# A change to a kernel

A Trainium2 kernel in raw Bass. Each change is traced through the code before it is run; then its result is given, and at the end why.

## The inputs

The reference program's inputs, by name, type and shape:

~~~text
x: float32 [6250, 256]
src: int32 [200000]
dst: int32 [200000]
edge_attr_3: float32 [200000, 3]
L0_gnn_W: float32 [256, 256]
L0_gnn_a_src: float32 [8, 32]
L0_gnn_a_dst: float32 [8, 32]
L0_gnn_edge_W: float32 [256, 3]
L0_gnn_edge_b: float32 [256]
L0_gnn_bias: float32 [256]
L0_ffn_Wr: float32 [256, 8]
L0_ffn_br: float32 [8]
L0_ffn_W1: float32 [8, 256, 512]
L0_ffn_b1: float32 [8, 512]
L0_ffn_W2: float32 [8, 512, 256]
L0_ffn_b2: float32 [8, 256]
L0_ffn_gamma: float32 [256]
L0_ffn_beta: float32 [256]
~~~

## The kernel

This version passes the check below. Parts that the changes do not touch are left out, as marked.

~~~python
from contextlib import ExitStack
import concourse.bass as bass
from concourse import mybir
F32, BF16, I32, U32 = mybir.dt.float32, mybir.dt.bfloat16, mybir.dt.int32, mybir.dt.uint32
ALU, ACT, AX = mybir.AluOpType, mybir.ActivationFunctionType, mybir.AxisListType
P = 128
N, E = 6250, 200000
D, H, HD = 256, 8, 32
EF = 3
FF, NX, TOPK = 512, 8, 2
LN_EPS = 1e-5
CAPACITY = float(-(-N * 5 // (4 * NX)))
BIG = 1e30
ALL_ONES = -1
TILES = -(-N // P)
NT = TILES + TILES % 2
LASTROWS = N - (TILES - 1) * P
NODE_RING = 4
X_PIECES = 4
W = 4
SLOTS = P * W
Q = 16 // W
PAIRS = W // 2
EPP = -(-E // P)
# ... lines 25 to 28 left out
GROUPS = -(-BLOCKS // P)
UNIT = 256
# ... lines 31 to 34 left out
ROW = D + H
TABROW = D + 2 * H
DUMMY = TILES * P
SCRATCH = DUMMY
REC = 2 + EF + 1
SRC_BITS, MOD_BITS, WAY_BITS = 13, 7, 8
# ... lines 41 to 44 left out
KA = 3 * EF
KE = 3 * (KA + 1)
ITEMS = 2 * BLOCKS
ITILES = -(-ITEMS // P)
# ... lines 49 to 56 left out
def merge_moments(nc, dve, stats, halves, moments, made, rows=(0, NT), before=0):
# ... lines 58 to 62 left out
    dve.wait_ge(made, 6 * before + 3)
    nc.vector.tensor_scalar(moments[:, r, 0], halves[:, 0, r], 0.5, None, ALU.mult)
    nc.vector.scalar_tensor_tensor(halves[:, 3, r], halves[:, 1, r], 0.25, halves[:, 1, r], ALU.mult, ALU.mult).then_inc(made, 1)
    dve.wait_ge(made, 6 * before + 4)
# ... lines 67 to 69 left out
class Scope(ExitStack):
    def __init__(self, nc):
        super().__init__()
        self.nc = nc
    def sb(self, name, shape, dt=F32):
        return self.enter_context(self.nc.sbuf_tensor(name, shape, dt))
    def ps(self, name, shape, dt=F32):
# ... lines 77 to 85 stand in the diff
    block = bass.ds(b0, n) if not isinstance(b0, int) else slice(b0, b0 + n)
    nc.sync.dma_start(scr["block_attr"].rearrange("c (b s) -> b c s", s=SLOTS)[block, :, :], parts[0:n, :, :]).then_inc(stored, 16)
class Chain:
    def __init__(self, engine, sem, first=0):
        self.engine, self.sem, self.first, self.n = engine, sem, first, 0
    def link(self, ins):
        self.n += 1
        ins.then_inc(self.sem, 1)
    def wait(self):
        if self.n:
            self.engine.wait_ge(self.sem, self.first + self.n)
def by_unit(v):
    return v.rearrange("p (u s) -> p u s", u=HALVES)
def move_words(nc, x, j, held, to, moved):
    way = 1 << j
    x.wait()
    x.link(nc.vector.tensor_scalar(moved, held, 31 - WAY_AT - j, 31, ALU.logical_shift_left, ALU.arith_shift_right))
    x.wait()
    x.link(nc.vector.scalar_tensor_tensor(to, moved, ALL_ONES, held, ALU.bitwise_xor, ALU.bitwise_and))
    x.wait()
    x.link(nc.vector.copy_predicated(by_unit(to)[:, :, way:], by_unit(moved)[:, :, 0:UNIT - way], by_unit(held)[:, :, 0:UNIT - way]))
def move_attrs(nc, x, j, attrs, moved):
    way = 1 << j
    for f in range(EF):
        v = by_unit(attrs[:, f, :])
        ins = nc.vector.copy_predicated(v[:, :, way:][:, :, ::-1], by_unit(moved)[:, :, 0:UNIT - way][:, :, ::-1],
                                        v[:, :, 0:UNIT - way][:, :, ::-1])
# ... lines 113 to 122 stand in the diff
    x.link(nc.vector.tensor_scalar(near, near, base_mod, None, ALU.subtract))
    x.wait()
    x.link(nc.vector.tensor_scalar(near, near, P - 1, None, ALU.bitwise_and))
# ... lines 126 to 132 stand in the diff
    x.wait()
    x.link(nc.vector.tensor_scalar(flags[:, 1:P], new[:, 1:P], -BIG, None, ALU.mult))
def part_attrs(nc, x, i, attrs, parts):
    of = parts[:, EF * i:EF * (i + 1), :]
    x.wait()
    if i < 2:
        x.link(nc.vector.tensor_copy(of, attrs))
        x.wait()
# ... lines 141 to 143 left out
def prologue(nc, a, scr, keep):
    with Scope(nc) as m:
# ... lines 146 to 150 left out
        rec = m.sb("rec", [P, EPP, REC])
# ... lines 152 to 163 left out
        run_f = m.sb("run_f", [P, GROUPS * HALVES])
        run_i = m.sb("run_i", [P, GROUPS * HALVES], I32)
        slot_at = m.sb("slot_at", [P, HALVES, UNIT])
        row_at, base = keep["row_at"], keep["base"]
# ... lines 168 to 174 stand in the diff
        dummy = m.sb("no_node", [1, TABROW])
        ones = m.sb("ones", [P, P])
        zero = m.sb("zero", [P, ROW])
        stats = m.sb("stats", [P, NT, 6])
# ... lines 179 to 203 left out
        turned, moved = (work[:, 1, i * SLOTS:(i + 1) * SLOTS].bitcast(I32) for i in range(2))
        small = {n: work[:, 1, 2 * SLOTS + i * P:2 * SLOTS + (i + 1) * P] for i, n in enumerate(("near", "ok", "place", "new"))}
# ... lines 206 to 209 left out
        words = rec[:, :, :].rearrange("p e w -> p (e w)")
# ... lines 211 to 214 left out
        rec_i = rec[:, :, :].bitcast(I32)
# ... lines 216 to 230 left out
        block = m.enter_context(nc.Block())
# ... lines 232 to 244 left out
        def _(sp):
# ... lines 246 to 248 left out
            for p0, p1 in ((1, most + 1), (most + 1, whole)):
                before = bass.AP(ids.tensor, p0 * EPP - 1, [[EPP, p1 - p0], [1, EPP + 1]])
# ... lines 251 to 253 left out
            for p0, p1 in ((0, most), (most, whole)):
                sp.dma_start(src_i[p0:p1, :], a["src"][p0 * EPP:p1 * EPP].rearrange("(p e) -> p e", e=EPP)).then_inc(s["src_loaded"], 16)
            sp.dma_start(src_i[whole:P, 0:rest], a["src"][whole * EPP:E].rearrange("(p e) -> p e", p=1)).then_inc(s["src_loaded"], 16)
            for p0, p1 in ((0, most), (most, whole)):
                sp.dma_start(attr[p0:p1, :], flat[p0 * EPP * EF:p1 * EPP * EF].rearrange("(p e) -> p e", p=p1 - p0)).then_inc(s["attr_loaded"], 16)
            sp.dma_start(attr[whole:P, 0:rest * EF], flat[whole * EPP * EF:E * EF].rearrange("(p e) -> p e", p=1)).then_inc(s["attr_loaded"], 16)
# ... lines 260 to 264 left out
            sp.dma_start(bias[:, :], a["gnn_bias"].partition_broadcast(P)).then_inc(s["bias_loaded"], 16)
# ... lines 266 to 268 left out
            sp.dma_start(scr["records"][P * EPP:P * EPP + UNIT, :].rearrange("(p e) w -> p (e w)", p=P), rec_pad[:, :]).then_inc(s["rec_stored"], 16)
            sp.wait_ge(s["attr_copied"], 1)
            sp.wait_ge(s["rec_filled"], 3)
            sp.dma_start(scr["records"][0:P * EPP, :].rearrange("(p e) w -> p (e w)", p=P), words).then_inc(s["rec_stored"], 16)
            sp.wait_ge(s["dummy_made"], 4)
            sp.dma_start(scr["sums"][OUTSCR:SUM_ROWS, :].rearrange("(t p) n -> p t n", p=P),
                         zero[:, :].unsqueeze(1).broadcast_to([P, ITILES, ROW])).then_inc(s["dummy_stored"], 16)
            sp.dma_start(scr["rows"][DUMMY:DUMMY + 1, :], dummy[:, :]).then_inc(s["dummy_stored"], 16)
            def store(t, b, rows=slice(0, P)):
                sp.wait_ge(s["rows_made"], t + 1)
                to = block_of(scr["rows"].rearrange("(t p) n -> t p n", p=P), t)
                sp.dma_start(to[rows, :], out_rows[rows, b, :]).then_inc(s_stored[b], 16)
            node_loop(nc.sync, lambda: None, lambda t, b, turn: store(t, b), NT - 1)
            store(NT - 1, (NT - 1) % NODE_RING, slice(1, P))
# ... lines 283 to 289 stand in the diff
            sp.dma_start(scr["bases"].rearrange("(g p) -> p g", p=P), base_int[:, :], allow_slow_non_contiguous=True).then_inc(s["base_stored"], 16)
# ... lines 291 to 297 stand in the diff
            nc.gpsimd.iota(npos, pattern=[[-1, EPP]], base=0, channel_multiplier=-EPP,
                           allow_small_or_imprecise_dtypes=True).then_inc(s["consts_made"], 1)
            nc.gpsimd.memset(x_all[:, TILES - 1:NT, :], 0.0).then_inc(s["zeros_made"], 1)
            nc.gpsimd.memset(keep["ident"][:, :], 0.0).then_inc(s["ident_made"], 1)
# ... lines 302 to 371 left out
        def _(pe):
# ... lines 373 to 387 left out
                nc.tensor.transpose(p_last, col[:, EPP - 1:EPP], keep["ident"][:, :]).then_inc(s["last_up"], 1)
                pe.wait_ge(s["table"], made + 1)
                nc.tensor.transpose(p_carry, carry_row[0:1, n, 0:P], keep["ident"][0:1, 0:1]).then_inc(s["last_down"], 1)
# ... lines 391 to 399 left out
                    last = nc.tensor.transpose(p_xT[b][:, i, :], xn[:, b, i * P:(i + 1) * P], keep["ident"][:, :])
# ... lines 401 to 408 left out
            def first():
# ... lines 410 to 418 left out
        def _(act):
# ... lines 420 to 455 left out
            def first():
# ... lines 457 to 473 left out
        def _(dve):
# ... lines 475 to 495 left out
            def link(ins):
                count[0] += 1
                ins.then_inc(s["table"], 1)
                dve.wait_ge(s["table"], count[0])
# ... lines 500 to 526 left out
                nc.vector.tensor_scalar(corner[:, i, :], keep["ident"][:, :], slot[:, i * SUB:i * SUB + 1], None, ALU.mult).then_inc(s["corner_made"], 1)
# ... lines 528 to 607 left out
            nc.vector.tensor_copy(keep["item"][:, :, 0], base[:, :]).then_inc(s["based"], 1)
# ... lines 609 to 611 left out
            x.wait()
            nc.vector.memset(firsts[:, 0, 0:1], 0.0).then_inc(s["rows_out"], 1)
            for i in range(3):
                part_attrs(nc, x, i, planes[:, 1:, :], parts)
            x.wait()
            nc.vector.memset(firsts[:, 0, 1:2], 0.0).then_inc(s["attr_made"], 1)
            for g in range(1, GROUPS):
                make_words(x, g, keep["planes"].bitcast(I32)[:, g - 1, 0, :])
            x.wait()
# ... lines 621 to 623 left out
RING = 2
class Step:
    def __init__(self, s):
        self.s = s
    def of(self, i, u):
        self.par = u
        self.turn = i
        return self
    def next(self):
        return Step(self.s + 1).of(self.turn + (1 if self.par else 0), 1 - self.par)
    def prev(self):
# ... lines 635 to 657 stand in the diff
        dots = m.sb("dots", [P, RING, Q, W, H])
        raw = m.sb("raw", [P, Q, W, H])
        full = m.sb("full", [P, Q, W, H])
        score = m.sb("score", [P, Q, W, H])
        row_top = m.sb("row_top", [P, Q, H])
# ... lines 663 to 665 left out
        weighted = m.sb("weighted", [P, Q, W, ROW])
        sums = m.sb("sums", [P, RING, Q, ROW])
# ... lines 668 to 671 left out
        item, last_ok = keep["item"], keep["last_ok"]
        item_to = m.sb("item_to", [P, GROUPS])
        item_i = m.sb("item_i", [P, GROUPS, 2], I32)
        last_new = m.sb("last_new", [P, GROUPS])
        lane = m.sb("lane", [P, 1])
# ... lines 677 to 686 stand in the diff
        p_turn = m.ps("p_turn", [P, 512])
        p_sum = [m.ps(f"p_sum{i}", [P, 512]) for i in range(2)]
        p_near = p_pick[:, 0:TABROW]
        p_rowT, p_back = p_turn[0:Q * H, 0:P], p_turn[:, 2 * P:2 * P + Q * H]
# ... lines 691 to 697 stand in the diff
        s_win = [m.sem(f"s_win_loaded{i}") for i in range(RING)]
# ... lines 699 to 705 stand in the diff
            for k in range(STEPS - 2):
                body(straight(k))
            last()
        assert STEPS % RING == 0 and Q == 4
        turn = P // Q
        rest = STEPS - RING - 2 - (GROUPS - 1) * turn
        assert rest > 2 and turn % RING == 0
        def base_of(engine, q, b):
            col = keep["base_i"][0:1, q.s * Q + b:q.s * Q + b + 1] if isinstance(q.s, int) else keep["base_i"][0:1, bass.ds(q.s * Q + b, 1)]
# ... lines 715 to 729 stand in the diff
                cols = scr["block_attr"].rearrange("c (n e) -> n c e", e=Q * SLOTS)
                v = block_of(cols, q.s)
                for j in range(3):
                    sp.dma_start(attrT[KA * j:KA * (j + 1), q.par, :, :].rearrange("c q e -> c (q e)"), v).then_inc(s_attr[q.par], 16)
            def load_flags(q):
                if q.since(RING):
                    sp.wait_ge(s["tops"], q.prev().s)
                rows = scr["block_flags"].rearrange("(n q) h r -> n (q h) r", q=Q)
# ... lines 738 to 747 stand in the diff
                    if b == 0 and q.since(RING):
                        sp.wait_ge(s["picked"], Q * q.prev().s)
                    sp.dma_start(win[:, q.par, b, :], scr["rows"][bass.ds(node, P), :]).then_inc(s_win[q.par], 16)
            def store(q):
                sp.wait_ge(s["sums"], Q * q.s + Q)
# ... lines 753 to 762 stand in the diff
                if q.since(1):
                    store(q.prev())
# ... lines 765 to 771 stand in the diff
                sp.wait_ge(s["items_made"], 3)
                for name, tile in (("items", item), ("item_of", item_i)):
                    sp.dma_start(scr[name].rearrange("(g p) e -> p g e", p=P), tile[:, :, :]).then_inc(s["items_stored"], 16)
            def items_in():
                sp.wait_ge(s["items_stored"], 32)
# ... lines 777 to 790 left out
            for k in range(RING):
                load(straight(k))
            for k in range(RING):
                body(straight(k))
# ... lines 795 to 801 stand in the diff
            for k in range(RING + (GROUPS - 1) * turn, STEPS - 2):
                body(straight(k))
                if k == ITEMS_AT:
                    items_out()
                if k == ITEMS_AT + 2:
                    items_in()
            last()
# ... lines 809 to 817 stand in the diff
                    if b or q.since(1):
                        pool.wait_ge(s["near"], Q * q.s + b)
# ... lines 820 to 826 stand in the diff
                    gather(straight(k))
                early_steps = -(-(ITILES - 1) * P // (2 * Q) // RING) * RING
                assert early_steps <= STEPS - 2 * RING
# ... lines 830 to 832 left out
                for t in range(ITILES - 1):
                    pool.indirect_dma_start(keep["parts"][:, t, :], None, scr["sums"][0:early_steps * Q * P, :],
                                            bass.IndirectOffsetOnAxis(ap=keep["item_of"][:, t:t + 1], axis=0)).then_inc(keep["pool_dma"]["parts"], 16)
            steps(gather, last)
        @block.tensor
        def _(pe):
            def front(q, b):
                n = q.s * Q + b
                some = b or q.since(1)
                if b == 0:
                    pe.wait_ge(s_attr[q.par], 48 * (q.turn + 1))
# ... lines 844 to 851 left out
                if some:
                    pe.wait_ge(s["near"], n)
                if b == 0:
                    pe.wait_ge(s["hotT"], q.s + 1)
                    pe.wait_ge(s_win[q.par], 16 * Q * (q.turn + 1))
                nc.tensor.matmul(p_near, hotT[:, q.par, b, :], win[:, q.par, b, :], start=True, stop=True).then_inc(s["picked"], 1)
            def turn_rows(q):
                pe.wait_ge(s["row_top"], q.s + 1)
                if q.since(1):
                    pe.wait_ge(s["below"], q.s)
                nc.tensor.transpose(p_rowT, row_top[:, :, :].rearrange("p q h -> p (q h)"), keep["ident"][:, :]).then_inc(s["rowT"], 1)
            def turn_back(q):
                pe.wait_ge(s["tops"], q.s + 1)
                nc.tensor.sem_inc(s["waited_by_pe"], 1)
                nc.tensor.transpose(p_back, tops[:, q.par, :], keep["ident"][0:Q * H, 0:Q * H]).then_inc(s["back"], 1)
            def add_up(q, b):
                n = q.s * Q + b
                pe.wait_ge(s["hot"], n + 1)
                pe.wait_ge(s["weighted"], n + 1)
                if b == 0:
                    pe.wait_ge(s["own_weight"], q.s + 1)
                if b > 1 or q.since(1):
                    pe.wait_ge(s["sums"], n - 1)
# ... lines 875 to 883 stand in the diff
                    add_up(before, 2)
                turn_back(q)
                if ahead:
# ... lines 887 to 894 left out
                add_up(q, 1)
            def last():
                body(straight(STEPS - 2), 1)
# ... lines 898 to 903 stand in the diff
            steps(body, last)
        @block.scalar
# ... lines 906 to 928 stand in the diff
                if q.since(RING):
                    before = q.prev()
                    act.wait_ge(s["full"], before.s)
                    act.wait_ge(s["prod"], PAIRS * (Q * (before.s - 1) + b + 1))
                nc.scalar.copy(near[:, q.par, b, :], p_near).then_inc(s["near"], 1)
            def weights(q):
                act.wait_ge(s["below"], q.s + 1)
                if q.since(1):
                    act.wait_ge(s["summed"], Q * q.s)
                of = below[:, :, :, :].rearrange("p q k h -> p (q k) h")
                nc.scalar.activation(p_weight.rearrange("p q k h -> p (q k) h"), of, ACT.Exp).then_inc(s["weight"], 1)
                nc.scalar.activation(weighted[:, :, :, D:ROW].rearrange("p q k h -> p (q k) h"), of, ACT.Exp).then_inc(s["own_weight"], 1)
            def keep_tops(q):
                act.wait_ge(s["tops"], q.s + 1)
                to = keep["tops"][:, q.s, :] if isinstance(q.s, int) else keep["tops"][:, bass.ds(q.s, 1), :].rearrange("p o e -> p (o e)")
                nc.scalar.copy(to, tops[:, q.par, 0:P:P - 1]).then_inc(s["tops_kept"], 1)
            def move_sums(q, b):
                n = q.s * Q + b
                act.wait_ge(s["summed"], n + 1)
                if q.since(RING):
                    act.wait_ge(s_stored[q.par], 16 * q.turn)
                nc.scalar.copy(sums[:, q.par, b, :], p_sum[b % 2][:, 0:ROW]).then_inc(s["sums"], 1)
            def body(q, ahead=2):
                n, before = q.next(), q.prev()
# ... lines 953 to 988 left out
        def _(dve):
# ... lines 990 to 1015 left out
                nc.vector.tensor_reduce(row_top[:, :, :], score[:, :, :, :].rearrange("p q k h -> p q h k"), AX.X, ALU.max).then_inc(s["row_top"], 1)
# ... lines 1017 to 1041 left out
            def body(q, ahead=True):
                n, before = q.next(), q.prev()
# ... lines 1044 to 1060 left out
            def prepare_merge():
                row, col = keep["item_row"], keep["item_col"]
                pairs = row[:, 0:ITEMS].rearrange("p (b e) -> p b e", e=2)
                even_i, own, gain, flags, to = keep["even_i"], keep["own"], keep["gain"], keep["chain_flags"], keep["to"]
# ... lines 1065 to 1071 left out
                nc.vector.memset(flags[:, :], -BIG).then_inc(s["merge"], 1)
                dve.wait_ge(s["merge"], 4)
                nc.vector.tensor_tensor(gain[:, 1:BLOCKS], pairs[0:1, 0:BLOCKS - 1, 0], pairs[0:1, 1:BLOCKS, 0], ALU.subtract).then_inc(s["merge"], 1)
                nc.vector.tensor_scalar(even_i[:, :], even_i[:, :], 1, None, ALU.bitwise_and).then_inc(s["merge"], 1)
                nc.vector.tensor_tensor(ends[:, :], col[:, :], keep["item_next"][:, :], ALU.not_equal).then_inc(s["merge"], 1)
                nc.vector.tensor_tensor(away[:, :], keep["item_of"][:, :], own[:, :], ALU.subtract).then_inc(s["merge"], 1)
                nc.vector.tensor_tensor(flags[:, 1:ITEMS], row[0:H, 1:ITEMS], row[0:H, 0:ITEMS - 1], ALU.not_equal).then_inc(s["merge"], 1)
                nc.vector.tensor_tensor(keep["twice"][:, :], pairs[0:H, :, 1], pairs[0:H, :, 0], ALU.is_equal).then_inc(s["merge"], 1)
                ends_of = row[:, 0:(ITILES - 1) * P].rearrange("p (t q) -> p t q", q=P)[:, :, P - 1]
                last_node = ends_of[0:ITILES - 1, :]
                nc.vector.tensor_tensor(own_end[:, :], last_node, keep["ident"][0:ITILES - 1, 0:ITILES - 1], ALU.mult).then_inc(s["merge"], 1)
                for t in range(ITILES - 1):
                    nc.vector.tensor_tensor(keep["at_end"][:, t, t:t + 1], col[:, t:t + 1], ends_of[:, t:t + 1], ALU.is_equal).then_inc(s["merge"], 1)
                n = 11 + ITILES - 1
                dve.wait_ge(s["merge"], n)
                nc.vector.tensor_scalar(gain[:, 1:BLOCKS], gain[:, 1:BLOCKS], float(Q), 1.0, ALU.mult, ALU.add).then_inc(s["merge"], 1)
                nc.vector.tensor_copy(even[:, :], even_i[:, :]).then_inc(s["merge"], 1)
                nc.vector.tensor_scalar(flags[:, 1:ITEMS], flags[:, 1:ITEMS], -BIG, None, ALU.mult).then_inc(s["merge"], 1)
                nc.vector.tensor_reduce(last_of[:, :], own_end[:, :], AX.X, ALU.add).then_inc(s["merge"], 1)
                for t in range(ITILES):
                    rows = P if t < ITILES - 1 else ITEMS - t * P
                    nc.vector.tensor_scalar(keep["together"][0:rows, t, :], row[0:rows, t * P:(t + 1) * P], col[0:rows, t:t + 1], None, ALU.is_equal).then_inc(s["merge"], 1)
                dve.wait_ge(s["merge"], n + 4 + ITILES)
                nc.vector.tensor_scalar(ends[:, :], ends[:, :], even[:, 0:1], None, ALU.mult).then_inc(s["merge"], 1)
                nc.vector.scalar_tensor_tensor(keep["goes_on"][:, :, :], row[0:ITILES - 1, :].rearrange("o (t p) -> o t p", p=P), last_of[:, 0:1],
                                               spread(keep["later"][:, :], P), ALU.is_equal, ALU.mult).then_inc(s["merge"], 1)
                nc.vector.tensor_scalar(gain[:, Q:BLOCKS:Q], gain[:, Q:BLOCKS:Q], float(Q * (P - 1)), None, ALU.add).then_inc(s["merge"], 1)
                dve.wait_ge(s["merge"], n + 5 + ITILES)
                nc.vector.tensor_tensor(away[:, :], away[:, :], ends[:, :], ALU.mult).then_inc(s["merge"], 1)
# ... lines 1101 to 1106 stand in the diff
                if k == 0:
                    x.n, x.first = 0, i * EXPANDED
                if k < 2 * WAY_BITS:
                    held, to = (words, turned[:, :]) if k // 2 % 2 == 0 else (turned[:, :], words)
                    if k % 2 == 0:
                        move_words(nc, x, WAY_BITS - 1 - k // 2, held, to, moved[:, :])
                    else:
# ... lines 1114 to 1120 stand in the diff
                elif k == 2 * WAY_BITS + 1:
                    part_attrs(nc, x, 0, attrs, parts)
                elif k == 2 * WAY_BITS + 2:
                    part_attrs(nc, x, 1, attrs, parts)
                    part_attrs(nc, x, 2, attrs, parts)
# ... lines 1126 to 1131 stand in the diff
                y.link(nc.vector.tensor_scalar(keep["lane_i"][:, :], keep["lane_i"][:, :], Q - 1, None, ALU.bitwise_and))
                y.wait()
                y.link(nc.vector.tensor_copy(lane[:, :], keep["lane_i"][:, :]))
                y.wait()
                y.link(nc.vector.scalar_tensor_tensor(sum_row_at[:, :], lane[:, 0:1].broadcast_to([P, GROUPS]), 1.0 - P, keep["row_at"][:, :],
                                                      ALU.mult, ALU.add))
                y.wait()
                nc.vector.tensor_copy(item_i[:, :, 0], sum_row_at[:, :]).then_inc(s["items_made"], 1)
                y.link(nc.vector.tensor_tensor(last_new[:, :], item[:, :, 1], item[:, :, 0], ALU.not_equal))
                y.link(nc.vector.tensor_tensor(item_to[:, :], item[:, :, 1], item[:, :, 0], ALU.subtract))
                y.wait()
                y.link(nc.vector.tensor_tensor(last_new[:, :], last_new[:, :], last_ok[:, :], ALU.mult))
                y.wait()
                y.link(nc.vector.tensor_tensor(item_to[:, :], item_to[:, :], last_new[:, :], ALU.mult))
                y.link(nc.vector.tensor_tensor(item[:, :, 1], item[:, :, 1], keep["block_f"][:, :], ALU.add))
                y.wait()
                y.link(nc.vector.scalar_tensor_tensor(item_to[:, :], item_to[:, :], float(Q), sum_row_at[:, :], ALU.mult, ALU.add))
                y.link(nc.vector.tensor_tensor(item[:, :, 1], item[:, :, 1], last_ok[:, :], ALU.mult))
                y.wait()
                nc.vector.tensor_copy(item_i[:, :, 1], item_to[:, :]).then_inc(s["items_made"], 1)
                nc.vector.tensor_tensor(item[:, :, 1], item[:, :, 1], keep["block_f"][:, :], ALU.subtract).then_inc(s["items_made"], 1)
            def last():
# ... lines 1154 to 1156 left out
                for b in range(2, Q):
                    weigh(straight(STEPS - 1), b)
            nc.vector.memset(attrT[:, :, :, :], 1.0).then_inc(s["ones_set"], 1)
            nc.vector.memset(flags[:, :, :], 0.0).then_inc(s["ones_set"], 1)
# ... lines 1161 to 1166 stand in the diff
                body(straight(k))
            for i in range(GROUPS - 1):
                for u in range(turn):
                    body(straight(RING + i * turn + u))
# ... lines 1171 to 1176 left out
def merge_blocks(nc, scr, keep):
    with Scope(nc) as m:
# ... lines 1179 to 1181 left out
        scale = m.sb("item_scale", [H, ITEMS])
# ... lines 1183 to 1203 left out
        rows = lambda t: P if t < ITILES - 1 else last_n
        blocks_in = lambda g: min(P, BLOCKS - g * P)
        block = m.enter_context(nc.Block())
# ... lines 1207 to 1222 left out
        def _(dve):
# ... lines 1224 to 1229 left out
                nc.vector.tensor_scalar(in_row[0:n, g, :], keep["node_at"][0:n, :], keep["base_mod"][0:n, g:g + 1], gains[0:n, g:g + 1],
                                        ALU.is_equal, ALU.mult).then_inc(s["hots"], 1)
            dve.wait_ge(s["tops_in"], 16 * Q)
            odd = flat.rearrange("h (b e) -> h b e", e=2)[:, :, 1]
            flags = keep["chain_flags"]
# ... lines 1235 to 1244 left out
            nc.vector.tensor_tensor_scan(past[:, :], sum_row[:, :], keep["before"][:, 0:1].broadcast_to([NT, P]), 0.0, ALU.add, ALU.add).then_inc(s["past"], 1)
# ... lines 1246 to 1282 left out
                nc.tensor.transpose(p_scales[0:n, t, :], scale[:, t * P:t * P + n], keep["ident"][0:H, 0:H]).then_inc(s["turned"], 1)
# ... lines 1284 to 1299 left out
                    nc.tensor.matmul(p_past[:, P:P + 1], keep["before"][:, :], past[:, P - 1:P], start=True, stop=True).then_inc(s["carry"], 1)
                if t == 3:
                    pe.wait_ge(s["at_made"], 1)
                    nc.tensor.transpose(p_at[:, :], sum_row[:, :], keep["ident"][0:NT, 0:NT]).then_inc(s["at_up"], 1)
EXP_AT = (3, 17, 24)
INDEX_AT = 22
def epilogue(nc, a, scr, keep, out):
# ... lines 1307 to 1313 left out
    with Scope(nc) as m:
# ... lines 1315 to 1355 left out
        block = m.enter_context(nc.Block())
# ... lines 1357 to 1379 left out
        def _(pool):
# ... lines 1381 to 1386 left out
            for g, (t0, t1) in enumerate(firsts):
                for t in range(t0, min(t1, TILES)):
                    rows = P if t < TILES - 1 else LASTROWS
# ... lines 1390 to 1403 left out
        def _(pe):
            def turn(t, b):
                rows = P if t < TILES - 1 else LASTROWS
# ... lines 1407 to 1410 left out
                    last = nc.tensor.transpose(p_T[b][:, i, :], moe[:, t, i * P:(i + 1) * P], keep["ident"][:, :])
# ... lines 1412 to 1457 left out
        def _(act):
# ... lines 1459 to 1492 left out
            def gelu(j, b, cols=2 * P):
                for n in range(TOPK * hidden):
# ... lines 1495 to 1498 left out
                    nc.scalar.activation(act_h[:, b, n, 0:cols], p_up[n % 4][:, 0:cols], ACT.Gelu,
                                         bias=b1[:, k, f:f + 1]).then_inc(s["act_h"], 1)
# ... lines 1501 to 1558 left out
            def link(ins):
                count[0] += 1
                ins.then_inc(s["small"], 1)
                dve.wait_ge(s["small"], count[0])
# ... lines 1563 to 1579 left out
            link(nc.vector.tensor_tensor(r_["scale"][:, :], r_["q"][:, :], r_["under"][:, :], ALU.add))
# ... lines 1581 to 1647 left out
        "a_dst": "L0_gnn_a_dst", "edge_W": "L0_gnn_edge_W", "edge_b": "L0_gnn_edge_b", "gnn_bias": "L0_gnn_bias",
        "Wr": "L0_ffn_Wr", "br": "L0_ffn_br", "W1": "L0_ffn_W1", "b1": "L0_ffn_b1", "W2": "L0_ffn_W2",
        "b2": "L0_ffn_b2", "gamma": "L0_ffn_gamma", "beta": "L0_ffn_beta"}
def build(nc, a, out):
# ... lines 1652 to 1659 stand in the diff
        pool_dma = {n: m.sem("s_pool_" + n) for n in ("enc_loaded", "enc_moved", "subs", *(f"runs{g}" for g in range(GROUPS)), "parts")}
        acc_loaded = [m.sem(f"s_acc_loaded{g}") for g in range(5)]
        whole = dict(spent=[], pool_dma=pool_dma, acc_loaded=acc_loaded, sum_at=m.sb("sum_at", [P, NT], I32), ident=m.sb("ident", [P, P]), x1=m.sb("x1", [P, NT, D]))
        edge_part(nc, a, scr, whole)
        epilogue(nc, a, scr, whole, out)
def edge_part(nc, a, scr, whole):
    with Scope(nc) as m:
        keep = dict(
            whole, node_at=m.sb("node_at", [P, P]), expander=m.sb("expander", [KE, D], BF16),
            base_i=m.sb("base_i", [1, BLOCKS], I32), tops=m.sb("block_tops", [Q * H, STEPS, 2]),
            base_mod=m.sb("base_mod", [P, GROUPS]), base_tile=m.sb("base_tile", [P, GROUPS]),
            item_row=m.sb("item_row", [P, ITILES * P]), item_col=m.sb("item_col", [P, ITILES]), item_next=m.sb("item_next", [P, ITILES]),
            item_of=m.sb("item_of_in", [P, ITILES], I32), items_loaded=m.sem("s_items_loaded"),
            even_i=m.sb("item_even_i", [P, 1], I32), lane_i=m.sb("lane_i", [P, 1], I32), own=m.sb("item_own", [P, ITILES]), tile_at=m.sb("tile_at", [P, NT]),
            node_id=m.sb("node_id", [P, NT]), before=m.sb("before", [NT, NT]), later=m.sb("later", [ITILES - 1, ITILES]),
# ... lines 1675 to 1680 stand in the diff
        def over_planes(rows, n):
            at_[0] += n
            assert at_[0] <= (GROUPS - 1) * PLANES * SLOTS
            return flat[0:rows, at_[0] - n:at_[0]]
# ... lines 1685 to 1707 left out
~~~

## The check

Each version is built for the chip and then run in the instruction-level simulator with its race detector on. The run must end, and the outputs must be finite and agree with the reference within bounds. A version can fail by a data race, a semaphore race, a deadlock, NaN or inf, wrong values, a read of memory that it has not written, or a refusal by the build. The simulator fills memory that was never written with NaN and refuses most reads of bytes that still belong to an earlier tile.

## Change 1, to the kernel above

~~~diff
--- before.py
+++ after.py
@@ -77,9 +77,8 @@
         return self.enter_context(self.nc.psum_tensor(name, shape, dt))
     def sem(self, name):
         return self.enter_context(self.nc.semaphore(name))
-def store_table(nc, scr, b0, n, ro, flags, places, stored):
+def store_table(nc, scr, b0, n, flags, places, stored):
     block = bass.ds(b0, n) if not isinstance(b0, int) else slice(b0, b0 + n)
-    nc.sync.dma_start(scr["block_rows"][block, :], ro[0:n, :, :].rearrange("p r w -> p (r w)")).then_inc(stored, 16)
     nc.sync.dma_start(scr["block_flags"][block, :, :], flags[0:n, :].unsqueeze(1).broadcast_to([n, H, P])).then_inc(stored, 16)
     nc.sync.dma_start(scr["block_places"][block, :], places[0:n, :]).then_inc(stored, 16)
 def store_attrs(nc, scr, b0, n, parts, stored):
@@ -113,10 +112,12 @@
     x.link(ins)
 def make_rows_of(nc, x, words, base, base_mod, t, ro, flags, item, last_ok):
     x.wait()
-    nc.vector.tensor_scalar(ro[:, :, 0:W].bitcast(I32), words.rearrange("p (r k) -> p r k", k=W), (1 << SRC_BITS) - 1, DUMMY,
-                            ALU.bitwise_and, ALU.bitwise_xor)
+    x.link(nc.vector.tensor_scalar(ro[:, 0:W, :].bitcast(I32), words.rearrange("p (r k) -> p k r", k=W), (1 << SRC_BITS) - 1, DUMMY,
+                                   ALU.bitwise_and, ALU.bitwise_xor))
     heads = words.rearrange("p (r k) -> p r k", k=W)[:, :, 0]
     near, ok, place, new = t["near"][:, :], t["ok"][:, :], t["place"][:, :], t["new"][:, :]
+    x.wait()
+    nc.vector.tensor_copy(ro[:, 0:W, :], ro[:, 0:W, :].bitcast(I32))
     nc.vector.tensor_scalar(ok, heads, float(1 << VALID_AT), None, ALU.is_ge)
     x.link(nc.vector.tensor_scalar(near, heads, SRC_BITS, P - 1, ALU.logical_shift_right, ALU.bitwise_and))
     x.wait()
@@ -126,7 +127,7 @@
     x.wait()
     x.link(nc.vector.scalar_tensor_tensor(place, near, 1.0, ok, ALU.add, ALU.mult))
     x.wait()
-    nc.vector.tensor_scalar(ro[:, :, W], place, -1.0, 1.0, ALU.mult, ALU.add)
+    nc.vector.tensor_scalar(ro[:, W, :], place, -1.0, 1.0, ALU.mult, ALU.add)
     x.link(nc.vector.tensor_tensor(new[:, 1:P], place[:, 1:P], place[:, 0:P - 1], ALU.not_equal))
     nc.vector.tensor_copy(last_ok, ok[:, P - 1:P])
     x.link(nc.vector.tensor_tensor(item, base, place[:, P - 1:P], ALU.add))
@@ -168,7 +169,7 @@
         base_mod, base_tile = keep["base_mod"], keep["base_tile"]
         firsts = m.sb("firsts", [P, 2, GROUPS])
         row = m.sb("first_row", [P, GROUPS])
-        ro = m.sb("ro", [P, P, W + 1])
+        ro = keep["ro"]
         flags = m.sb("flags", [P, P])
         base_int = m.sb("base_int", [P, GROUPS], I32)
         bias = m.sb("bias", [P, D])
@@ -283,7 +284,7 @@
             for b in range(NODE_RING):
                 sp.wait_ge(s_stored[b], 16 * len(range(b, NT, NODE_RING)))
             sp.wait_ge(s["rows_out"], 1)
-            store_table(nc, scr, 0, P, ro, flags, small["place"], s["table_stored"])
+            store_table(nc, scr, 0, P, flags, small["place"], s["table_stored"])
             sp.wait_ge(s["attr_made"], 1)
             store_attrs(nc, scr, 0, P, parts, s["table_stored"])
             sp.wait_ge(s["base_made"], 1)
@@ -291,7 +292,7 @@
             sp.wait_ge(s["base_stored"], 16)
             sp.dma_start(keep["base_i"][:, :], scr["bases"][0:BLOCKS].rearrange("(o n) -> o n", o=1)).then_inc(s["base_loaded"], 16)
             sp.wait_ge(s["base_loaded"], 16)
-            sp.wait_ge(s["table_stored"], 64)
+            sp.wait_ge(s["table_stored"], 48)
             sp.wait_ge(s["dummy_stored"], 32)
         @block.gpsimd
         def _(pool):
@@ -635,23 +636,20 @@
         return Step(self.s - 1).of(self.turn - (0 if self.par else 1), 1 - self.par)
     def since(self, n):
         return not isinstance(self.s, int) or self.s >= n
-EXPANDED = 4 * WAY_BITS + 7 + 5
+EXPANDED = 4 * WAY_BITS + 8 + 5
 STORED_AT, LOADED_AT = 22, P // Q - RING - 2
-ROWS_RING = 4
+TURNED_AT = 2 * WAY_BITS + 3
 ITEMS_AT = RING + (GROUPS - 1) * (P // Q) + 1
 def straight(k):
     return Step(k).of(k // RING, k % RING)
 def edge_loop(nc, a, scr, keep):
     with Scope(nc) as m:
-        rec = m.sb("rec_in", [P, ROWS_RING, Q, W + 1])
-        rec_i = rec[:, :, :, :].bitcast(I32)
         attrT = m.sb("attrT", [KE, RING, Q, SLOTS], BF16)
         flags = m.sb("flags_in", [Q * H, RING, P + 1])
         win = m.sb("win", [P, RING, Q, TABROW])
         src = m.sb("src_in", [P, RING, Q, W, TABROW])
         apart = m.sb("apart", [P, P])
         hot = m.sb("hot", [P, RING, Q, P])
-        places = m.sb("places", [P, RING, Q, P])
         hotT = m.sb("hotT", [P, RING, Q, P])
         near = m.sb("near", [P, RING, Q, TABROW])
         prod = m.sb("prod", [P, W, D])
@@ -677,10 +675,13 @@
         sum_row_at = m.sb("sum_row_at", [P, GROUPS])
         turned = m.sb("l_words_turned", [P, SLOTS], I32)
         moved = m.sb("l_moved", [P, SLOTS], I32)
-        ro = m.sb("l_ro", [P, P, W + 1])
+        ro = keep["ro"]
+        row_src = m.sb("row_src", [P, 2, W, P], I32)
+        row_near = m.sb("row_near", [P, 2, P])
         head_flags = m.sb("l_flags", [P, P])
         parts = m.sb("l_parts", [P, KA, SLOTS], BF16)
-        small = {n: m.sb("l_rows_" + n, [P, P], dt) for n, dt in (("near", I32), ("ok", F32), ("place", F32), ("new", F32))}
+        small = {n: m.sb("l_rows_" + n, [P, P], dt) for n, dt in (("near", I32), ("ok", F32), ("place", F32))}
+        small["new"] = head_flags
         last_of = m.sb("last_of", [ITILES - 1, 1])
         p_enc = [m.ps(f"p_enc{i}", [P, 2, D]) for i in range(4)]
         p_pick = m.ps("p_pick", [P, 512])
@@ -691,7 +692,6 @@
         p_weight = p_turn[:, 3 * P:3 * P + Q * W * H].rearrange("p (q k h) -> p q k h", q=Q, k=W)
         assert Q * W * H <= P
         row_of = lambda v: v.rearrange("p (q h) -> p q h", q=Q)
-        s_rec = [m.sem(f"s_rec_loaded{i}") for i in range(ROWS_RING)]
         s_attr = [m.sem(f"s_attr_loaded{i}") for i in range(RING)]
         s_flags = [m.sem(f"s_flags_loaded{i}") for i in range(RING)]
         s_places = [m.sem(f"s_places_loaded{i}") for i in range(RING)]
@@ -699,7 +699,7 @@
         s_src = [[m.sem(f"s_gathered{i}{q}") for q in range(Q)] for i in range(RING)]
         s_stored = [m.sem(f"s_sums_stored{i}") for i in range(RING)]
         names = """waited_by_pe waited_by_pool ones_set apart hot far hotT picked near enc prod dots raw full score row_top rowT run tops back below
-            weight own_weight weighted merge summed sums tops_kept moved rows_out attr_made table_stored item items_made items_stored""".split()
+            weight own_weight weighted merge summed sums tops_kept moved rows_out rows_up rows_turned attr_made table_stored item items_made items_stored""".split()
         s = {n: m.sem("l_" + n) for n in names}
         block = m.enter_context(nc.Block())
         def steps(body, last):
@@ -715,15 +715,6 @@
             return engine.value_load(col, min_val=0, max_val=SCRATCH)
         @block.sync
         def _(sp):
-            def load_rows(q):
-                if q.s >= ROWS_RING:
-                    before = straight(q.s - ROWS_RING)
-                    for b in range(Q):
-                        sp.wait_ge(s_src[before.par][b], 16 * W * (before.turn + 1))
-                    sp.wait_ge(s["hot"], Q * (before.s + 1))
-                rows = scr["block_rows"].rearrange("(n q) (r w) -> n r q w", q=Q, w=W + 1)
-                v = rows[q.s, :, :, :] if isinstance(q.s, int) else rows[bass.ds(q.s, 1), :, :, :].rearrange("o r q w -> (o r) q w")
-                sp.dma_start(rec[:, q.s % ROWS_RING, :, :], v).then_inc(s_rec[q.s % ROWS_RING], 16)
             def load_attr(q):
                 if q.since(RING):
                     sp.wait_ge(s["enc"], PAIRS * Q * (q.prev().s))
@@ -738,10 +729,10 @@
                 sp.dma_start(flags[:, q.par, 0:P], block_of(rows, q.s)).then_inc(s_flags[q.par], 16)
             def load_places(q):
                 if q.since(RING):
-                    sp.wait_ge(s["hotT"], q.prev().s)
+                    sp.wait_ge(s["picked"], Q * q.prev().s)
                 rows = scr["block_places"].rearrange("(n q) r -> n (q r)", q=Q)
                 v = rows[q.s:q.s + 1, :] if isinstance(q.s, int) else rows[bass.ds(q.s, 1), :]
-                sp.dma_start(places[:, q.par, :, :].rearrange("p q r -> p (q r)"), v.broadcast_to([P, Q * P])).then_inc(s_places[q.par], 16)
+                sp.dma_start(hotT[:, q.par, :, :].rearrange("p q r -> p (q r)"), v.broadcast_to([P, Q * P])).then_inc(s_places[q.par], 16)
             def load_windows(q):
                 for b in range(Q):
                     node = base_of(nc.sync, q, b)
@@ -753,10 +744,9 @@
                 rows = scr["sums"][0:BLOCKS * P, :].rearrange("(n p q) e -> n p (q e)", q=Q, p=P)
                 sp.dma_start(rows[q.s, :, :], sums[:, q.par, :, :].rearrange("p q e -> p (q e)")).then_inc(s_stored[q.par], 16)
             def load(q):
-                load_rows(q)
-                load_places(q)
                 load_attr(q)
                 load_windows(q)
+                load_places(q)
                 load_flags(q)
             def body(q):
                 load(q.next().next())
@@ -765,7 +755,7 @@
             def store_group(i, n):
                 b0 = i * P + P
                 sp.wait_ge(s["rows_out"], i + 1)
-                store_table(nc, scr, b0, n, ro, head_flags, small["place"], s["table_stored"])
+                store_table(nc, scr, b0, n, head_flags, small["place"], s["table_stored"])
                 sp.wait_ge(s["attr_made"], i + 1)
                 store_attrs(nc, scr, b0, n, parts, s["table_stored"])
             def items_out():
@@ -795,7 +785,7 @@
             for i in range(GROUPS - 1):
                 for u in range(turn):
                     if u == LOADED_AT:
-                        sp.wait_ge(s["table_stored"], 64 * (i + 1))
+                        sp.wait_ge(s["table_stored"], 48 * (i + 1))
                     body(straight(RING + i * turn + u))
                     if u == STORED_AT:
                         store_group(i, P)
@@ -809,9 +799,12 @@
         @block.gpsimd
         def _(pool):
             def gather(q):
-                pool.wait_ge(s_rec[q.s % ROWS_RING], 16 * (q.s // ROWS_RING + 1))
-                nc.gpsimd.sem_inc(s["waited_by_pool"], 1)
+                group, first = divmod(q.s, turn)
+                if first == 0:
+                    pool.wait_ge(s["rows_turned"], (W + 1) * (group + 1))
+                    nc.gpsimd.sem_inc(s["waited_by_pool"], 1)
                 for b in range(Q):
+                    at_block = first * Q + b
                     if q.since(RING):
                         pool.wait_ge(s["weighted"], Q * q.prev().prev().s + b + 1)
                         nc.gpsimd.sem_inc(s["waited_by_pool"], 1)
@@ -820,7 +813,7 @@
                         nc.gpsimd.sem_inc(s["waited_by_pool"], 1)
                     for k in range(W):
                         pool.indirect_dma_start(src[:, q.par, b, k, :], None, scr["rows"],
-                                                bass.IndirectOffsetOnAxis(ap=rec_i[:, q.s % ROWS_RING, b, k:k + 1], axis=0)
+                                                bass.IndirectOffsetOnAxis(ap=row_src[:, group % 2, k, at_block:at_block + 1], axis=0)
                                                 ).then_inc(s_src[q.par][b], 16)
             def last():
                 for k in (STEPS - 2, STEPS - 1):
@@ -875,9 +868,18 @@
                 for k in range(W):
                     last = nc.tensor.matmul(p_sum[b % 2][:, 0:ROW], hot[:, q.par, b, :], weighted[:, b, k, :], start=(k == 0), stop=(k == W - 1))
                 last.then_inc(s["summed"], 1)
+            def turn_table(group, k):
+                if group:
+                    pe.wait_ge(s["rows_out"], group)
+                if group or k:
+                    pe.wait_ge(s["rows_turned"], (W + 1) * group + k)
+                nc.tensor.transpose(p_turn[:, P:2 * P], ro[:, k, :], keep["ident"][:, :]).then_inc(s["rows_up"], 1)
             def body(q, ahead=2):
                 n, before = q.next(), q.prev()
                 turn_rows(q)
+                group, u = divmod(q.s - RING, turn)
+                if 0 <= group < GROUPS - 1 and 0 <= u - TURNED_AT <= W:
+                    turn_table(group + 1, u - TURNED_AT)
                 if ahead:
                     front(n, 1)
                 if q.since(1):
@@ -898,6 +900,8 @@
                 body(straight(STEPS - 1), 0)
                 for b in range(2, Q):
                     add_up(straight(STEPS - 1), b)
+            for k in range(W + 1):
+                turn_table(0, k)
             for b in range(Q):
                 front(straight(0), b)
             front(straight(1), 0)
@@ -906,23 +910,22 @@
         def _(act):
             def make_hot(q, b):
                 n = q.s * Q + b
-                if b == 0:
-                    act.wait_ge(s_rec[q.s % ROWS_RING], 16 * (q.s // ROWS_RING + 1))
+                group, at_block = divmod(n, P)
+                if at_block == 0:
+                    act.wait_ge(s["rows_turned"], (W + 1) * (group + 1))
                 if b or q.since(1):
                     act.wait_ge(s["hot"], n)
-                nc.scalar.activation(apart[:, :], keep["node_at"][:, :], ACT.Abs, bias=rec[:, q.s % ROWS_RING, b, W:W + 1]).then_inc(s["apart"], 1)
+                nc.scalar.activation(apart[:, :], keep["node_at"][:, :], ACT.Abs, bias=row_near[:, group % 2, at_block:at_block + 1]).then_inc(s["apart"], 1)
                 act.wait_ge(s["apart"], n + 1)
                 if q.since(RING):
                     act.wait_ge(s["summed"], Q * q.prev().prev().s + b + 1)
                 nc.scalar.activation(hot[:, q.par, b, :], apart[:, :], ACT.Relu, scale=-1.0, bias=1.0).then_inc(s["hot"], 1)
             def make_hotT(q):
                 act.wait_ge(s_places[q.par], 16 * (q.turn + 1))
-                of = places[:, q.par, :, :].rearrange("p q r -> p (q r)")
+                of = hotT[:, q.par, :, :].rearrange("p q r -> p (q r)")
                 nc.scalar.activation(of, of, ACT.Abs, scale=-1.0, bias=keep["after_p"][:, 0:1]).then_inc(s["far"], 1)
                 act.wait_ge(s["far"], q.s + 1)
-                if q.since(RING):
-                    act.wait_ge(s["picked"], Q * q.prev().s)
-                nc.scalar.activation(hotT[:, q.par, :, :].rearrange("p q r -> p (q r)"), of, ACT.Relu, scale=-1.0, bias=1.0).then_inc(s["hotT"], 1)
+                nc.scalar.activation(of, of, ACT.Relu, scale=-1.0, bias=1.0).then_inc(s["hotT"], 1)
             def move_near(q, b):
                 n = q.s * Q + b
                 act.wait_ge(s["picked"], n + 1)
@@ -1101,6 +1104,10 @@
                 dve.wait_ge(s["merge"], n + 8 + ITILES)
                 nc.vector.tensor_tensor(to[:, :], away[:, :], own[:, :], ALU.add).then_inc(s["merge"], 1)
                 dve.wait_ge(s["merge"], n + 9 + ITILES)
+            def keep_turned(group, k):
+                dve.wait_ge(s["rows_up"], (W + 1) * group + k + 1)
+                turned_to = row_src[:, group % 2, k, :] if k < W else row_near[:, group % 2, :]
+                nc.vector.tensor_copy(turned_to, p_turn[:, P:2 * P]).then_inc(s["rows_turned"], 1)
             def expand(i, k):
                 attrs, words = keep["planes"][:, i, 1:PLANES, :], keep["planes"][:, i, 0, :].bitcast(I32)
                 group = lambda v: v[:, i + 1:i + 2]
@@ -1114,7 +1121,7 @@
                         move_attrs(nc, x, WAY_BITS - 1 - k // 2, attrs, moved[:, :])
                 elif k == 2 * WAY_BITS:
                     if i:
-                        dve.wait_ge(s["table_stored"], 64 * i)
+                        dve.wait_ge(s["table_stored"], 48 * i)
                     make_rows_of(nc, x, words, group(keep["base"]), group(keep["base_mod"]), small, ro, head_flags, item[:, i + 1, 1:2], group(last_ok))
                     x.wait()
                     nc.vector.memset(last_new[:, 0:1], 0.0).then_inc(s["rows_out"], 1)
@@ -1126,6 +1133,8 @@
                     x.wait()
                     assert x.n == EXPANDED
                     nc.vector.memset(last_new[:, 1:2], 0.0).then_inc(s["attr_made"], 1)
+                elif 0 <= k - TURNED_AT <= W:
+                    keep_turned(i + 1, k - TURNED_AT)
             def make_items():
                 y = Chain(dve, s["item"])
                 y.link(nc.vector.tensor_scalar(item[:, :, 1], item[:, :, 1], -1.0, None, ALU.add))
@@ -1161,6 +1170,8 @@
             nc.vector.memset(head_flags[:, 0:1], -BIG)
             dve.wait_ge(s["ones_set"], 2)
             x = Chain(dve, s["moved"])
+            for k in range(W + 1):
+                keep_turned(0, k)
             for b in range(Q):
                 front(straight(0), b)
             for k in range(RING):
@@ -1652,8 +1663,7 @@
     def dram(name, shape, dt=F32):
         return nc.dram_tensor("t_" + name, shape, dt, kind="Internal").ap()
     scr = dict(rows=dram("node_rows", (NT * P, TABROW)), slots=dram("edge_slots", (P * SUBS, SUB)),
-               records=dram("edge_records", (P * EPP + UNIT, REC)), block_rows=dram("block_rows", (GROUPS * P, P * (W + 1))),
-               block_flags=dram("block_flags", (GROUPS * P, H, P)), block_places=dram("block_places", (GROUPS * P, P)), block_attr=dram("block_attr", (KA, GROUPS * P * SLOTS), BF16),
+               records=dram("edge_records", (P * EPP + UNIT, REC)), block_flags=dram("block_flags", (GROUPS * P, H, P)), block_places=dram("block_places", (GROUPS * P, P)), block_attr=dram("block_attr", (KA, GROUPS * P * SLOTS), BF16),
                bases=dram("block_bases", (GROUPS * P,), I32),
                items=dram("items", (GROUPS * P, 2)), item_of=dram("item_of", (GROUPS * P, 2), I32), sums=dram("block_sums", (SUM_ROWS, ROW)))
     with Scope(nc) as m:
@@ -1675,6 +1685,7 @@
             to=m.sb("chain_to", [P, ITILES], I32), planes=m.sb("kept_planes", [P, GROUPS - 1, PLANES, SLOTS]),
             row_at=m.sb("row_at", [P, GROUPS]), base=m.sb("base", [P, GROUPS]), block_f=m.sb("block_f", [P, GROUPS]),
             item=m.sb("item", [P, GROUPS, 2]), after_p=m.sb("after_p", [P, 1]), last_ok=m.sb("last_ok", [P, GROUPS]),
+            ro=m.sb("ro", [P, W + 1, P]),
         )
         prologue(nc, a, scr, keep)
         flat, at_ = keep["planes"][:, :, :, :].rearrange("p g f s -> p (g f s)"), [0]
~~~

### Trace

1. Hunks in order.
 - `store_table` loses the `ro` argument and one DMA.
 - `make_rows_of` writes `ro` as [block, k, row], links the integer write and adds an in-place int to float copy.
 - Prologue takes `ro` from `keep`; waits go from 64 to 48.
 - `EXPANDED` +1; `TURNED_AT` = 17; `rec_in`, `places` and `s_rec` go.
 - `row_src`, `row_near` arrive; `small["new"]` aliases `head_flags`; semaphores `rows_up`, `rows_turned` arrive.
 - Sync: `load_rows` goes, `load_places` targets `hotT` and moves after the windows.
 - Pool and ACT index `row_src` and `row_near`; `make_hotT` works in place.
 - PE gains `turn_table` into `p_turn[:, P:2 * P]`; DVE gains `keep_turned`.
 - The DRAM tensor `block_rows` goes; `keep` gains `ro`.

2. DMA counts. `store_table` now issues flags and places, `store_attrs` one more: 3 × 16 = 48. The prologue wait is 48, the loop wait `48 * (i + 1)`, the DVE wait `48 * i`. With i = 0 the store sits at u = 22 and the wait at u = 28, so the loop's first wait is 48. For i = 1 DVE waits 48 before overwriting flags and places. The counts agree.

3. Link count. `make_rows_of` previously left the first `ro` write unlinked; it is now `x.link(...)`, one more, and `EXPANDED` goes from 4·7+7+5 to 4·7+8+5 = 41. The assert `x.n == EXPANDED` matches, and `x.first = i * EXPANDED` follows.

4. The conversion. `x.wait()` stands between the integer write and `nc.vector.tensor_copy(ro[:, 0:W, :], ro[:, 0:W, :].bitcast(I32))`. Can the in-place copy damage itself in a two-port mode? Source and destination have the same addresses and 4-byte elements, so each half reads and writes only its own words. Values are at most 8191, exact in fp32 and back in int32. The copy is not linked, but `rows_out` is incremented by a later DVE memset, and the Trainium skill's VectorE queue description gives strict FIFO; the later memset also follows several `x.wait()` calls on later links. No reader on DVE touches `ro` in between.

5. Layout. Old `rec` held partition r, block q, word w. Now `ro[:, k, :]` is [block, r]; its transpose is [r, block]. `row_src[:, group % 2, k, at_block]` is partition r, word k, one block. For q.s = 33, b = 2: group 1, first 1, at_block 6, block 134 = 128 + 6. ACT: n = 134, divmod by 128 gives (1, 6). Equal. The W row holds 1 − place, which the bias used before.

6. `new` aliasing `head_flags`. `new[:, 1:P]` is written, then `flags[:, 1:P] = new[:, 1:P] * -BIG` after `x.wait()`. Same elements, in place. Column 0 keeps −BIG from `nc.vector.memset(head_flags[:, 0:1], -BIG)`. Is the previous store still reading flags? The `table_stored` wait precedes `make_rows_of`. Fine.

7. First trips of the turning. PE: (0,0) has no wait; `ro` was written in the prologue, whose scope ended. `rows_up` = 1. DVE waits 0+0+1, copies, `rows_turned` = 1. PE (0,1) waits 1. After five: `rows_up` = 5, `rows_turned` = 5. ACT `make_hot` with at_block 0 waits 5; Pool with first 0 waits 5. Neither is needed by DVE before its five copies, so no cycle.

8. Middle trip. Group 1: DVE `expand(0, 14)` makes `rows_out` = 1. PE at q.s = 2 + 17 = 19 calls `turn_table(1, 0)`: waits `rows_out` ≥ 1 and `rows_turned` ≥ 5. DVE at k = 17 falls past the `elif` cases 14, 15, 16 into `keep_turned(1, 0)`, waiting for `rows_up` ≥ 6. At q.s = 23, k = 21, `rows_turned` = 10. Pool's first use is step 32, its wait is 10; ACT likewise. PE waits only for DVE's work of earlier steps, `rows_out` and the preceding copy, so no cycle appears. Whether the omitted DVE lines call `expand` for k of 17 to 21 is not printed; the printed `elif` needs it.

9. Reuse of `ro`. The next `make_rows_of` overwrites it at the following group's k = 14. DVE itself waited for `rows_up` of all five transposes, so PE's reads have ended.

10. Reuse of `row_src`. Group 2 goes into slot 0 at steps 51 to 55; group 0 ended at step 31. DVE by then has weighted steps far past 31, which needs those gathers landed and ACT's hot matrices behind later ACT results. The waits of `weigh` are omitted, yet Pool's own `weighted` pacing keeps gathers two steps ahead at most. A 20-step gap covers `row_near` too.

11. `hotT` as DMA target. `load_places(q)` waits `picked` ≥ 4·(q.s − 1); for q.s = 2 that is 4, all matmuls of step 0, the last readers of slot 0. ACT waits `s_places`, writes Abs in place, waits `far`, writes Relu, and only then is `hotT` incremented, on which PE waits. Dropping ACT's `picked` wait is covered, since the DMA itself waited for it.

12. Does moving places behind windows close a cycle? `load_attr` waits on `enc` of step q−2 and windows on `picked` of step q−2. ACT's old `make_hotT` already needed those picks, and PE's `enc` and `picked` matmuls of step q−2 need nothing of step q. No cycle.

13. PSUM. `p_turn` holds `p_rowT` at columns 0–127, the new area at 128–255, `p_back` at 256–287 and `p_weight` at 384–511: no overlap in bytes. The new area's previous reader is covered by `rows_turned`. Suspicion: `turn_table` follows `turn_rows(q)` at once, its waits long met, while a reader of `p_rowT` may be active in the same bank, quadrant 0. The skill's PSUM page calls two engines on one bank × quadrant a collision, different columns included. The reader stands in omitted lines, so its order is not printed. In the printed code PE also issues `turn_rows(q)` before `add_up(before, 2)`, whose weighting belongs to the older step; whether that weighting reads `p_weight` beside PE is equally unprinted. This stays open as the main risk.

14. On the other side of the pair, `keep_turned` reads the bank after DVE's body(q). PE's `add_up(q, 1)` needs DVE's weighting of q within that body, which suggests ACT's `p_weight` write is finished by then.

15. Space. Edge loop: +2560 (`ro` in `keep`) − 2560 (`l_ro`) + 4096 + 1024 − 320 − 4096 − 512 = +192 bytes. The prologue is even. The merge gains 2560; its total cannot be formed.

16. Operands. Transposes read SBUF fp32 into PSUM fp32; DVE reads PSUM and writes SBUF int32 or fp32; the gather's index is an int32 [P, 1] column as before. All legal.

17. Weighing. Counts, layout, slots and semaphores agree. The riskiest new access is PE's transpose into `p_turn[:, P:2 * P]`, whose reuse is closed by `pe.wait_ge(s["rows_turned"], (W + 1) * group + k)`; its bank neighbourhood is the remaining doubt and would show as a PSUM conflict. The forecast is a pass.

Verdict before the run: it passes the check (chance of passing: 72 in 100).

### Result

The version failed with a data race.

~~~text
PsumBankConflict: PSUM bank conflict (core 0): DVE READ(p_turn) and the earlier PE WRITE(p_turn) both use PSUM bank 5, partitions 0-31, and nothing orders them: the earlier instruction is PE instruction #1035 and engine DVE is only synchronized with PE instructions through #1034.
Prior Instruction I-17255 :  PE Matmult wait:S[l_rows_turned]>=5 out=[dt.float32@p_turn_set+128:[[512, 128], [1, 128]]] in=[dt.float32@ident_set:[[128, 128], [1, 128]], dt.float32@ro_set:[[640, 128], [1, 128]]] start_tensor_calc=True stop_tensor_calc=True is_transpose=True tile_size=(128, 128) tile_position=(0, 0)  update:S[l_rows_up]++1
Current Instruction I-31290 : DVE TensorTensor wait:S[l_rowT]>=22 out=[dt.float32@weighted_set+2112:[[4224, 128], [264, 4], [1, 256]]] in=[dt.float32@src_in_set+2176:[[8704, 128], [272, 4], [1, 256]], dt.float32@p_turn_set+448:[[512, 128], [1, 32], [0, 32]]] op=AluOpType.mult  update:S[l_weighted]++1
~~~

## Trying a fix

Step 13 left this open. PE's `rows_turned` >= 5 marks `turn_table(1, 0)`; `WAY_BITS` is 8, so it runs at step 21. DVE's `rowT` >= 22 and `p_turn_set+448` mark step 20's block 2 weighing. For this patch, the write goes before PE's `rowT` increment and behind its `row_top` wait.

~~~diff
--- before.py
+++ after.py
@@ -853,4 +853,7 @@
                 if q.since(1):
                     pe.wait_ge(s["below"], q.s)
+                group, u = divmod(q.s - RING, turn)
+                if 0 <= group < GROUPS - 1 and 0 <= u - TURNED_AT <= W:
+                    turn_table(group + 1, u - TURNED_AT)
                 nc.tensor.transpose(p_rowT, row_top[:, :, :].rearrange("p q h -> p (q h)"), keep["ident"][:, :]).then_inc(s["rowT"], 1)
             def turn_back(q):
@@ -878,7 +881,4 @@
                 n, before = q.next(), q.prev()
                 turn_rows(q)
-                group, u = divmod(q.s - RING, turn)
-                if 0 <= group < GROUPS - 1 and 0 <= u - TURNED_AT <= W:
-                    turn_table(group + 1, u - TURNED_AT)
                 if ahead:
                     front(n, 1)
~~~

The table transpose now follows the waits on `row_top` and `below` and precedes the transpose that increments `rowT`, so DVE's weighing after `rowT` is ordered behind both. No count or space changes. Its wait on `rows_turned` needs only the preceding step's copy. The remaining risk is in left-out lines: `keep_turned` must likely come before the next `row_top`, or the copy meets the next `turn_rows`. A second hidden fault is possible, but a pass is more likely. Chance of passing: 82 in 100.

The patched version passed the check.

The run confirms that the table transpose, placed after the waits on `row_top` and `below` and before the `rowT` increment, meets no conflict; the patched version was not run on a chip. The patch cures the fault by order and keeps the whole change. It gives up the overlap of the table transpose with DVE's work after `rowT`. The forecast's place for `keep_turned` was a guess at left-out lines, marked "likely"; the pass fits it.

## Why change 1 failed

The rule comes from the message and the Trainium skill's PSUM page: two engines may not use one bank × quadrant at once, whichever columns they touch. By that page a chip raises `PSUM_COLLISION` and the read can return wrong data, so an overlap would harm a run.

Before the change, `turn_rows(q)` put PE's write between its `row_top` wait and the `rowT` increment, and no table transpose followed it.

The trace in hindsight. Step 13 reached the place: `turn_table` "follows `turn_rows(q)` at once, its waits long met", in a shared bank. It left the matter open because the reader's lines were omitted. They were not needed: `p_rowT` must be read after `rowT`, that read is in the same bank, and no printed wait holds `turn_table` behind it.

Step 17 was right that `rows_turned` closes the reuse of the table columns and that the bank neighbourhood stayed in doubt. It forecast a pass all the same.

Several numbers were wrong, because 7 is `MOD_BITS` and `WAY_BITS` is 8:
- In steps 1 and 8, `TURNED_AT` is 19.
- In step 3, `EXPANDED` is 45, not 41.
- In step 8, `make_rows_of` runs at k = 16, the copies at k = 19 to 23, and the transposes in steps 21 to 25.
- In step 9, the overwrite is at k = 16.
- In step 10, group 2 is turned in steps 53 to 57, a gap of 22 from step 31.

Step 4's strict FIFO does not make a same-engine read safe: the VectorE page shows that a later instruction can read what an earlier one on the same engine has not finished writing.

To carry over. When a new PE write goes into free columns of a PSUM bank in use, check it against every other engine's access to that bank in the same quadrants. A PE write issued just after the increment that releases a reader is not ordered with that reader by that increment; issue the write before that increment, as the patch does, or order the two by another wait.
